# A change to a kernel

A Trainium2 kernel in raw Bass. Each change is traced through the code before it is run; then its result is given, and at the end why.

## The inputs

From the reference program:

~~~python
kernel_name = 'mk_gnn_resnorm_d1_gnn_r8_0c3a28'
_drawn_inputs = setup_inputs
def setup_inputs(seed: int=0):
    np.random.seed(seed)
    _w = jnp.asarray
    def _rec_inputs():
        import jax
        import jax.numpy as jnp
        _gk = jax.random.key(seed)
        x = -0.000202 + 1 * jax.random.normal(jax.random.fold_in(_gk, 1), (12500, 128), jnp.float32)
        src = jax.random.randint(jax.random.fold_in(_gk, 2), (200000,), 0, 12500, jnp.int32)
        dst = jnp.minimum((12500 * jax.random.uniform(jax.random.fold_in(_gk, 3), (200000,)) ** 2.0).astype(jnp.int32), 99999)
        _o = jnp.argsort(dst, stable=True)
        src = src[_o]
        dst = dst[_o]
        edge_attr_128 = 7.68618e-05 + 1.00005 * jax.random.normal(jax.random.fold_in(_gk, 11), (200000, 128), jnp.float32)
        return (x, src, dst, edge_attr_128)
    x, src, dst, edge_attr_128 = _rec_inputs()
    def _L0_gnn_setup():
        import jax, jax.numpy as jnp
        import numpy as np
        HIDDEN = 128
        HEADS = 8
        HEAD_DIM = HIDDEN // HEADS
        N_NODES = 6250
        N_EDGES = 62500
        key = jax.random.key(seed)
        ks = jax.random.split(key, 12)
        s = 1.0 / np.sqrt(HIDDEN)
        inp = {'edge_state': jax.random.normal(ks[0], (N_NODES, HIDDEN), jnp.float32), 'lg_edge_index': jax.random.randint(ks[1], (2, N_EDGES), 0, N_NODES, jnp.int64), 'angle_emb': jax.random.normal(ks[2], (N_EDGES, HIDDEN), jnp.float32), 'Wq': jax.random.normal(ks[3], (HIDDEN, HIDDEN), jnp.float32) * s, 'bq': jnp.zeros((HIDDEN,), jnp.float32), 'Wk': jax.random.normal(ks[4], (HIDDEN, HIDDEN), jnp.float32) * s, 'bk': jnp.zeros((HIDDEN,), jnp.float32), 'Wv': jax.random.normal(ks[5], (HIDDEN, HIDDEN), jnp.float32) * s, 'bv': jnp.zeros((HIDDEN,), jnp.float32), 'We': jax.random.normal(ks[6], (HIDDEN, HIDDEN), jnp.float32) * s, 'Wskip': jax.random.normal(ks[7], (HIDDEN, HIDDEN), jnp.float32) * s, 'bskip': jnp.zeros((HIDDEN,), jnp.float32), 'Wbeta': jax.random.normal(ks[8], (3 * HIDDEN, 1), jnp.float32) * s, 'ln_gamma': jnp.ones((HIDDEN,), jnp.float32), 'ln_beta': jnp.zeros((HIDDEN,), jnp.float32)}
        return inp
    _L0_gnn_all = _L0_gnn_setup()
    _L0_gnn_in = {k: v for k, v in _L0_gnn_all.items() if k in ('Wq', 'bq', 'Wk', 'bk', 'Wv', 'bv', 'We', 'Wskip', 'bskip', 'Wbeta', 'ln_gamma', 'ln_beta')}
    del _L0_gnn_all
    return {'x': x, 'src': src, 'dst': dst, 'edge_attr_128': edge_attr_128, 'L0_gnn_Wq': _L0_gnn_in['Wq'], 'L0_gnn_bq': _L0_gnn_in['bq'], 'L0_gnn_Wk': _L0_gnn_in['Wk'], 'L0_gnn_bk': _L0_gnn_in['bk'], 'L0_gnn_Wv': _L0_gnn_in['Wv'], 'L0_gnn_bv': _L0_gnn_in['bv'], 'L0_gnn_We': _L0_gnn_in['We'], 'L0_gnn_Wskip': _L0_gnn_in['Wskip'], 'L0_gnn_bskip': _L0_gnn_in['bskip'], 'L0_gnn_Wbeta': _L0_gnn_in['Wbeta'], 'L0_gnn_ln_gamma': _L0_gnn_in['ln_gamma'], 'L0_gnn_ln_beta': _L0_gnn_in['ln_beta']}
def setup_inputs(seed=0):
    import zlib
    import numpy as np
    out = dict(_drawn_inputs(seed))
    spreads = {'L0_gnn_bq': (0.0, 0.386),
     'L0_gnn_bk': (0.0, 0.8),
     'L0_gnn_bv': (0.0, 0.1),
     'L0_gnn_bskip': (0.0, 0.1),
     'L0_gnn_ln_gamma': (1.0, 0.2),
     'L0_gnn_ln_beta': (0.0, 0.1)}
    factors = {}
    for name, (base, spread) in spreads.items():
        noise = np.random.default_rng([zlib.crc32(name.encode()), seed]).standard_normal(out[name].shape)
        drawn = base * np.exp(spread * noise) if base else spread * noise
        out[name] = jnp.asarray(drawn.astype(out[name].dtype))
    for name, factor in factors.items():
        out[name] = (out[name] * factor).astype(out[name].dtype)
    return out
~~~

## The kernel

This version passes the check below. Parts that the changes do not touch are left out, as marked.

~~~python
import math
from contextlib import ExitStack
import concourse.bass as bass
from concourse import mybir
F32 = mybir.dt.float32
BF16 = mybir.dt.bfloat16
I32 = mybir.dt.int32
ALU = mybir.AluOpType
ACT = mybir.ActivationFunctionType
AX_X = mybir.AxisListType.X
RMAX = bass.bass_isa.ReduceOp.max
P = 128
H = 8
D = 16
C = H * D
N_NODES = 12500
N_EDGES = 200000
TILES_G = 4
EDGES_G = TILES_G * P
TILES_Q = 2 * TILES_G
PAIRS = 2 * -(-N_EDGES // (4 * EDGES_G))
GROUPS = 2 * PAIRS
TILES = GROUPS * TILES_G
EDGES = TILES * P
BLOCKS = 99
ROWS = BLOCKS * P
OUT_BLOCKS = 98
AC = C + H
PAIR = TILES_Q * P
FP = PAIRS // 2
FK = GROUPS // FP
LAG = 4
KEPT = 112
EPS = 1e-5
RANGE = 60.0
BIG = 1e30
TB = 3
TSLOTS = 3
ROUND = 4
KVQ_DMAS = 6
W_DMAS = 6
ZERO_DMAS = 11
ZERO_W = BLOCKS * AC // ZERO_DMAS
UNITS = OUT_BLOCKS // 2
ALL_UNITS = UNITS + 2
UW = 2 * P
CG = C + 1
STAGES = ("xr", "seen", "gate", "keep", "mix", "inv1", "off1", "unit", "turn", "bend", "back", "rows", "spread", "inv2",
          "off2", "norm", "out")
IN_LOOP = (0, 1, 1, 1, 2, 1, 1, 1, 1, 1, 2, 1, 2, 1, 1, 1, 2)
BEHIND = (0, 1, 1, 1, 1, 1, 1, 1, 1, 1, 1, 1, 1, 1, 1, 1, 2)
STEPS = PAIRS + 28
def plan():
    at, ready = {}, []
    p0 = 0
    for u in range(ALL_UNITS):
        if u < UNITS:
            done = PAIRS * math.sqrt(min(1.0, (u + 1) * UW / N_NODES))
            p0 = max(p0 + 1, math.ceil(done + 5.2))
            if p0 < PAIRS + 4:
                p0 += p0 % 2
            ready.append(min(GROUPS, 2 * p0 - 8))
        else:
            p0 += 1
        step = p0
        for stage, near, far in zip(STAGES, IN_LOOP, BEHIND):
            step += near if step + near <= PAIRS else far
            at.setdefault(stage, {}).setdefault(step, []).append(u)
    last = max(max(steps) for steps in at.values())
    assert last < STEPS and max(ready) == GROUPS
    return at, ready
def build(nc, xT, x, eaT, srcT, dstT, dst, edgeT, w, out):
    ctx = ExitStack()
    with ctx:
        def sb(name, shape, dt=F32):
            return ctx.enter_context(nc.sbuf_tensor(name, shape, dt))
        def ps(name, shape):
            return ctx.enter_context(nc.psum_tensor(name, shape, F32))
        def sem(name):
            return ctx.enter_context(nc.semaphore(name))
        kv_tab = nc.dram_tensor("kv_tab", (ROWS, 2 * C), F32).ap()
        q_tab = nc.dram_tensor("q_tab", (ROWS, C), F32).ap()
        sum_tab = nc.dram_tensor("sum_tab", (ROWS, AC), F32).ap()
        first_tab = nc.dram_tensor("first_tab", (GROUPS, AC), F32).ap()
        max_tab = nc.dram_tensor("max_tab", (ROWS, H), F32).ap()
        rel_row = nc.dram_tensor("rel_row", (1, EDGES), BF16).ap()
        e_ps = [ps(f"e_ps{u}", [P, 512]) for u in range(2)]
        q_ps = [ps(f"q_ps{u}", [P, 512]) for u in range(2)]
        sum_ps = [ps(f"sum_ps{u}", [P, 512]) for u in range(2)]
        max_ps = ps("max_ps", [P, 512])
        neg_ps = max_ps[:, 256:257]
        wt_ps = ps("wt_ps", [P, 512])
        row_id = wt_ps[:, 256:257]
        wt = wt_ps[:, 0:2 * TILES_Q * H].rearrange("p (a t h) -> p a t h", a=4, t=TILES_G)
        w_kvq = sb("w_kvq", [P, 3 * C])
        b_kvq = sb("b_kvq", [P, 3 * C])
        we = sb("we", [P, C])
        wskip = sb("wskip", [P, CG])
        skip_row = sb("skip_row", [1, CG])
        skip_junk = sb("skip_junk", [P, C])
        bskip = sb("bskip", [P, C])
# ... lines 102 to 123 left out
        lows = sb("lows", [P, PAIRS])
        spread = sb("spread", [P, 4])
        wide = sb("wide", [P, 1], I32)
        kv = sb("kv", [P, 4, TILES_G, 2 * C])
# ... lines 128 to 186 left out
        def part(*shape):
            size = 1
            for n in shape:
                size *= n
            view = logit[:, carve[0]:carve[0] + size]
            carve[0] += size
            if len(shape) == 1:
                return view
            names = ["a", "b", "c"][:len(shape)]
            return view.rearrange(f"p ({' '.join(names)}) -> p {' '.join(names)}", **dict(zip(names, shape)))
        ring = part(ROUND, TILES_Q * H)
        u_sum = part(4, 2, AC)
# ... lines 199 to 201 left out
        u_bent = part(3, 2, P)
        u_row = part(4, 2, C)
        u_junk = part(2, C)
        u_rz = part(8, 2, H)
# ... lines 206 to 263 left out
        hotne_ok = sem("hotne_ok")
        disten_ok = sem("disten_ok")
        negm_ok = sem("negm_ok")
        exp_ok = sem("exp_ok")
        denom_ok = sem("denom_ok")
        rowid_ok = sem("rowid_ok")
        sums_ok = sem("sums_ok")
        kve_ok = sem("kve_ok")
        prod_ok = sem("prod_ok")
        logit_ok = sem("logit_ok")
        top_ok = sem("top_ok")
        negp_ok = sem("negp_ok")
        max_ok = sem("max_ok")
        hoten_ok = sem("hoten_ok")
        wv_ok = sem("wv_ok")
        rows_st = [sem(f"rows_st{p}") for p in range(2)]
        load_free = sem("load_free")
        edge_ld = sem("edge_ld")
        gap_ok = sem("gap_ok")
        again_ok = sem("again_ok")
        put_ok = sem("put_ok")
        mask_ok = sem("mask_ok")
        lower_ok = sem("lower_ok")
        end_ok = sem("end_ok")
        negs_ok = sem("negs_ok")
        scales_ok = sem("scales_ok")
        firsts_ld = sem("firsts_ld")
        firsts_ok = sem("firsts_ok")
        base_ld = sem("base_ld")
        fix_mm = sem("fix_mm")
        fix_ok = sem("fix_ok")
        fix_st = sem("fix_st")
        sums_st = sem("sums_st")
        rows_ld = [sem(f"rows_ld{p}") for p in range(2)]
        rows_out = [sem(f"rows_out{p}") for p in range(2)]
        spot_ld = sem("spot_ld")
        spot_mm = sem("spot_mm")
        spot_ev = sem("spot_ev")
        spot_out = sem("spot_out")
        xr_mm = sem("xr_mm")
        turn_mm = sem("turn_mm")
        back_mm = sem("back_mm")
        xr_ev = sem("xr_ev")
        gexp_ok = sem("gexp_ok")
        keep_ok = sem("keep_ok")
        unit_ok = sem("unit_ok")
        bend_ok = sem("bend_ok")
        row_ev = sem("row_ev")
        norm_ok = sem("norm_ok")
        den_ok = sem("den_ok")
        rz_ok = sem("rz_ok")
        att_ok = sem("att_ok")
        score_ok = sem("score_ok")
        gden_ok = sem("gden_ok")
        beta_ok = sem("beta_ok")
        gate_ready = sem("gate_ready")
        mix_ok = sem("mix_ok")
        bn_ok = [sem(f"bn_ok{k}") for k in range(2)]
        mv_ok = [sem(f"mv_ok{k}") for k in range(2)]
        inv_ok = [sem(f"inv_ok{k}") for k in range(2)]
        log_ok = [sem(f"log_ok{k}") for k in range(2)]
        eps_ok = sem("eps_ok")
        off_ok = [sem(f"off_ok{k}") for k in range(2)]
        ident2_ok = sem("ident2_ok")
        h_ld = sem("h_ld")
        h_st = sem("h_st")
        h_pe = sem("h_pe")
        h_act = sem("h_act")
        h_dve = sem("h_dve")
# ... lines 333 to 348 left out
        sum_rows = sum_tab.rearrange("(b p) c -> p b c", p=P)
        out_rows = out.rearrange("(b p) c -> p b c", p=P)
        dst_line = dst.rearrange("(one e) -> one e", one=1)
        later_rows = sum_tab[1:ROWS, :]
# ... lines 353 to 356 left out
        G_OWN, G_EXP, G_WV, G_DVE = 4, 18, 20, 23
        H_DVE, H_ACT, H_PE = 14, 10, 3
        at, ready = plan()
        SPOT_STEP = [t for t, us in at["xr"].items() if UNITS in us][0]
        def due(stage, t):
            return at[stage].get(t, [])
        def height(u):
            return P if u < UNITS else FP
        def unit_sums(u):
            return u_sum[:, u % 4, :, :] if u < UNITS else base[:, 2 * (u - UNITS):2 * (u - UNITS) + 2, :]
        xr_to = sum_ps[0][:, AC:AC + 2 * CG].rearrange("p (k c) -> p k c", k=2)
        turn_to = sum_ps[1][:, AC:AC + UW].rearrange("p (k c) -> p k c", k=2)
# ... lines 369 to 371 left out
        def back_to(u):
            return late_to if back_step[u] >= PAIRS + 2 else turn_to
        @block.sync
        def _(sp):
# ... lines 376 to 379 left out
            def table_load(i, j):
                sp.dma_start(xt_buf[:, j, :], xT[:, bass.ds((i * TSLOTS + j) * (TB * P), TB * P)]
                             ).then_inc(xt_ld[j], 16)
            def table_store(i, j):
                sp.wait_ge(tab_ev, (i * TSLOTS + j + 1) * TB)
                rows = bass.ds((i * TSLOTS + j) * TB, TB)
                sp.dma_start(kv_rows[:, rows, :], tab_buf[:, j, :, 0:2 * C]).then_inc(tab_st[j], 16)
                sp.dma_start(q_rows[:, rows, :], tab_buf[:, j, :, 2 * C:3 * C]).then_inc(tab_st[j], 16)
# ... lines 388 to 414 left out
            def window(g):
                return sp.value_load(dst_all[0:1, g * TILES_G:g * TILES_G + 1], min_val=0, max_val=N_NODES)
            def load_edges(q):
                if q >= 2:
                    sp.wait_ge(e_ok, 2 * q - 2)
                sp.dma_start(ea[:, q % 2, :], eaT[:, q * PAIR:(q + 1) * PAIR]).then_inc(ea_ld[q % 2], 16)
            def load_row(q):
                if q >= 2:
                    sp.wait_ge(hotne_ok, 2 * q - 2)
                sp.dma_start(row_b[:, q % 2, :], rel_row[:, q * PAIR:(q + 1) * PAIR].to_broadcast([P, PAIR])
                             ).then_inc(row_ld[q % 2], 16)
            def load_queries(q):
                nodes = [window(2 * q + u) for u in range(2)]
                if q >= 2:
                    sp.wait_ge(q_ok, 2 * q - 2)
                    sp.sem_inc(load_free, 1)
                for u in range(2):
                    sp.dma_start(q_win[:, 2 * (q % 2) + u, :], q_tab[bass.ds(nodes[u], P), :]
                                 ).then_inc(qw_ld[q % 2], 16)
            def store(g):
                w0 = window(g)
                if g:
                    sp.wait_ge(sums_st, 16 * g)
                else:
                    sp.wait_ge(zero_st, 32)
                sp.sem_inc(store_free, 1)
                sp.wait_ge(sums_ok, g + 1)
                sp.dma_start(later_rows[bass.ds(w0, KEPT), :], sums[1:1 + KEPT, g % 4, :]).then_inc(sums_st, 16)
            def store_first(q):
                par = q % 2
                sp.dma_start(first_tab[2 * q:2 * q + 2, :].rearrange("(one u) c -> one u c", one=1),
                             sums[0:1, 2 * par:2 * par + 2, :]).then_inc(rows_st[par], 16)
            def load_firsts():
                for p in range(2):
                    sp.wait_ge(rows_st[p], 16 * (PAIRS // 2))
                sp.dma_start(firsts[:, :, :], first_tab.rearrange("(p k) c -> p k c", k=FK)).then_inc(firsts_ld, 16)
            def load_unit(u):
                sp.wait_ge(sums_st, 16 * ready[u])
                if u >= 4:
                    sp.wait_ge(mix_ok, u - 3)
                if u >= 8:
                    sp.wait_ge(back_mm, u - 7)
                if u >= 2:
                    sp.wait_ge(att_ok, u - 1)
                    sp.wait_ge(xr_mm, u - 1)
                sp.dma_start(u_sum[:, u % 4, :, :], sum_rows[:, 2 * u:2 * u + 2, :]).then_inc(rows_ld[u % 2], 16)
                sp.dma_start(u_xt[:, u % 8, :, :], xT[:, u * UW:(u + 1) * UW].rearrange("p (k c) -> p k c", k=2)
                             ).then_inc(rows_ld[u % 2], 16)
            def store_unit(u):
                sp.wait_ge(norm_ok, u + 1)
                sp.dma_start(out_rows[:, 2 * u:2 * u + 2, :], u_row[:, u % 4, :, :]).then_inc(rows_out[u % 2], 16)
            with sp.If(grouped):
                for q in range(2):
                    load_edges(q)
                    load_row(q)
                    load_queries(q)
                sp.wait_ge(zeros_ok, 1)
                for row in (0, ROWS - P):
                    sp.dma_start(sum_tab[row:row + P, :], zeros[:, 0:AC]).then_inc(zero_st, 16)
                load_row(2)
                for q in range(2, STEPS):
                    if q < PAIRS:
                        load_edges(q)
                    if 4 <= q < PAIRS + 4:
                        store(2 * q - 8)
                    if q < PAIRS:
                        load_queries(q)
                    if q + 1 < PAIRS:
                        load_row(q + 1)
                    if 4 <= q < PAIRS + 4:
                        store(2 * q - 7)
                        store_first(q - 4)
                    if q == PAIRS + 4:
                        load_firsts()
                    for u in due("xr", q):
                        if u < UNITS:
                            load_unit(u)
                    for u in due("out", q):
                        if u < UNITS:
                            store_unit(u)
                for p in range(2):
                    sp.wait_ge(rows_out[p], 16 * ((UNITS + 1 - p) // 2))
                sp.wait_ge(spot_out, 16 * FK)
            sp.wait_ge(wide_ok, 1)
            general = sp.value_load(wide[0:1, 0:1], min_val=0, max_val=1)
            with sp.If(general):
                for k in range(ZERO_DMAS):
                    sp.dma_start(sum_zero[:, k * ZERO_W:(k + 1) * ZERO_W], zeros[:, :]).then_inc(g_init, 16)
                sp.wait_ge(g_low_ok, 1)
                sp.dma_start(max_tab.rearrange("(p j) h -> p (j h)", p=P), g_low).then_inc(g_init, 16)
                def tile_load(t):
                    sp.dma_start(g_ea, eaT[:, bass.ds(t * P, P)]).then_inc(g_ld, 16)
                    sp.dma_start(g_dst, dst_line[:, bass.ds(t * P, P)].to_broadcast([P, P])).then_inc(g_ld, 16)
                tile_load(0)
                with sp.Fori(1, TILES) as t:
                    for k in range(2):
                        sp.wait_ge(g_io[k], 16 * t)
                    tile_load(t)
                sp.wait_ge(g_init, 16 * (ZERO_DMAS + 1))
                for k in range(2):
                    sp.wait_ge(g_io[k], 16 * TILES)
                with sp.Fori(0, OUT_BLOCKS) as b:
                    sp.dma_start(h_sum, sum_tab[bass.ds(b * P, P), :]).then_inc(h_ld, 16)
                    sp.dma_start(h_xt, xT[:, bass.ds(b * P, P)]).then_inc(h_ld, 16)
                    sp.wait_ge(h_act, H_ACT * b + H_ACT)
                    sp.sem_inc(store_free, 1)
                    sp.dma_start(out[bass.ds(b * P, P), :], h_row).then_inc(h_st, 16)
                    sp.wait_ge(h_st, 16 * b + 16)
                    sp.sem_inc(store_free, 1)
        @block.gpsimd
        def _(pool):
            pool.memset(zeros[:, :], 0.0).then_inc(zeros_ok, 1)
            pool.iota(iota_pn[:, :], [[-1, P]], base=0, channel_multiplier=1,
                      allow_small_or_imprecise_dtypes=True).then_inc(iota_ok, 1)
            pool.iota(iota_n[:, :], [[1, P]], base=0, channel_multiplier=0,
                      allow_small_or_imprecise_dtypes=True).then_inc(iota_ok, 1)
# ... lines 531 to 538 left out
            for j in range(TSLOTS):
                pool.wait_ge(tab_st[j], 32 * tab_rounds)
            def gather(q):
                par = q % 2
                for u in range(2):
                    s = 2 * par + u
                    if q >= 2:
                        pool.wait_ge(kve_ok, 2 * q + u - 3)
                    for t in range(TILES_G):
                        tile = (2 * q + u) * TILES_G + t
                        pool.indirect_dma_start(
                            out=kv[:, s, t, :], out_offset=None, in_=kv_tab[:, :],
                            in_offset=bass.IndirectOffsetOnAxis(ap=src_all[:, tile:tile + 1], axis=0),
                        ).then_inc(kv_ld[s], 16)
            with pool.If(grouped):
                pool.wait_ge(ix_ld, 16)
                for q in range(PAIRS):
                    gather(q)
                pool.wait_ge(kve_ok, GROUPS - 2)
                for k in range(FK):
                    pool.indirect_dma_start(
                        out=spot_x[:, k, :], out_offset=None, in_=x[:, :],
                        in_offset=bass.IndirectOffsetOnAxis(ap=edge_i[:, 0, k:k + 1], axis=0),
                    ).then_inc(spot_ld, 16)
                pool.wait_ge(sums_st, 16 * GROUPS)
                for k in range(FK):
                    pool.indirect_dma_start(
                        out=base[:, k, :], out_offset=None, in_=sum_tab[:, :],
                        in_offset=bass.IndirectOffsetOnAxis(ap=edge_i[:, 0, k:k + 1], axis=0),
                    ).then_inc(base_ld, 16)
            pool.wait_ge(wide_steps, 2)
            pool.partition_all_reduce(spread[:, 2:4], spread[:, 0:2], P, RMAX).then_inc(spread_ok, 1)
            with pool.If(grouped):
                pool.wait_ge(put_ok, 1)
                for p in range(2):
                    pool.wait_ge(rows_out[p], 16 * ((UNITS + 1 - p) // 2))
                for k in range(FK):
                    u = UNITS + k // 2
                    if k % 2 == 0:
                        pool.wait_ge(norm_ok, u + 1)
                    pool.indirect_dma_start(
                        out=out[:, :], out_offset=bass.IndirectOffsetOnAxis(ap=put_i[:, k:k + 1], axis=0),
                        in_=u_row[0:FP, u % 4, k % 2, :], in_offset=None, bounds_check=OUT_BLOCKS * P - 1, oob_is_err=False,
                    ).then_inc(spot_out, 16)
            pool.wait_ge(wide_ok, 1)
            general = pool.value_load(wide[0:1, 0:1], min_val=0, max_val=1)
            with pool.If(general):
                def tile_rows(t):
                    pool.sem_inc(g_go, 1)
                    pool.tensor_copy(g_idx[:, 0:1], src_all[:, bass.ds(t, 1)]).then_inc(g_idx_ok, 1)
                    pool.tensor_copy(g_idx[:, 1:2], dst_all[:, bass.ds(t, 1)]).then_inc(g_idx_ok, 1)
                    pool.wait_ge(g_idx_ok, 2 * t + 2)
                    pool.sem_inc(g_go, 1)
                    for k, (to, table, col) in enumerate(((g_kv, kv_tab, 0), (g_q, q_tab, 1), (g_old, sum_tab, 1),
                                                          (g_old_max[:, :], max_tab, 1))):
                        pool.indirect_dma_start(
                            out=to, out_offset=None, in_=table[:, :],
                            in_offset=bass.IndirectOffsetOnAxis(ap=g_idx[:, col:col + 1], axis=0),
                        ).then_inc(g_get[k], 16)
                    pool.wait_ge(g_dve, G_DVE * (t + 1))
                    pool.sem_inc(g_go, 1)
                    for k, (table, of) in enumerate(((sum_tab, g_new), (max_tab, g_max[:, :]))):
                        pool.indirect_dma_start(
                            out=table[:, :], out_offset=bass.IndirectOffsetOnAxis(ap=g_put[:, :], axis=0),
                            in_=of, in_offset=None, bounds_check=ROWS - 1, oob_is_err=False,
                        ).then_inc(g_io[k], 16)
                pool.wait_ge(ix_ld, 16)
                pool.wait_ge(g_init, 16 * (ZERO_DMAS + 1))
                tile_rows(0)
                with pool.Fori(1, TILES) as t:
# ... lines 609 to 612 left out
        def _(pe):
            pe.wait_ge(w_ok, 1)
            def table_step(i, j, reuse):
                pe.wait_ge(xt_ld[j], 16 * (i + 1))
                for b in range(TB):
                    if reuse:
                        pe.wait_ge(tab_ev, (i * TSLOTS + j - 1) * TB + b + 1)
                    pe.matmul(tab_banks[b][:, 0:3 * C], xt_buf[:, j, b * P:(b + 1) * P], w_kvq[:, :],
                              start=True, stop=True).then_inc(tab_mm, 1)
# ... lines 622 to 656 left out
            def top_row(q, par, copied=None):
                pe.wait_ge(top_ok, q + 1)
                if copied is not None:
                    pe.wait_ge(negp_ok, q)
                    pe.wait_ge(negm_ok, copied)
                pe.transpose(max_ps[0:1, 0:P], top[:, par:par + 1], ident[:, :]).then_inc(topT_ok, 1)
            def max_spread(q, par, read, copied=None):
                pe.wait_ge(max_ok, q + 2)
                pe.wait_ge(negp_ok, read)
                if copied is not None:
                    pe.wait_ge(negm_ok, copied)
                pe.matmul(neg_ps, ones_f[:, :], neg_max[:, par:par + 1], start=True, stop=True
                          ).then_inc(maxb_ok, 1)
            seen = {"xr": 0, "turn": 0, "back": 0}
            def project(u, t):
                m = height(u)
                if u < UNITS:
                    pe.wait_ge(rows_ld[u % 2], 32 * (u // 2 + 1))
                else:
                    pe.wait_ge(spot_ev, u - UNITS + 1)
                pe.wait_ge(sums_ok, min(2 * t - 3, GROUPS))
                if u:
# ... lines 679 to 682 left out
                mm.then_inc(xr_mm, 1)
                seen["xr"] = u + 1
            def turn_free(t):
                pe.wait_ge(sums_ok, min(2 * t - 2, GROUPS))
                if seen["turn"]:
                    pe.wait_ge(bend_ok, seen["turn"])
                if seen["back"]:
                    pe.wait_ge(row_ev, seen["back"])
            def turn(u, t):
                m = height(u)
                pe.wait_ge(unit_ok, u + 1)
                turn_free(t)
                for k in range(2):
                    mm = pe.transpose(turn_to[:, k, 0:m], u_mix[0:m, u % 3, k, :], ident[0:m, 0:m])
                mm.then_inc(turn_mm, 1)
                seen["turn"] = u + 1
# ... lines 699 to 710 left out
            def node_sums(q, par, u, first_use=False):
                g = 2 * q + u
                s = 2 * par + u
                if u == 0:
                    if seen["xr"]:
                        pe.wait_ge(xr_ev, seen["xr"])
                    for n in due("xr", q + 1):
                        project(n, q + 1)
                else:
                    if seen["turn"]:
                        pe.wait_ge(bend_ok, seen["turn"])
                    if seen["back"]:
                        pe.wait_ge(row_ev, seen["back"])
                    for n in due("turn", q + 1):
                        turn(n, q + 1)
                    for n in due("back", q + 1):
                        turn_back(n, q + 1)
                pe.wait_ge(hoten_ok, g + 1)
# ... lines 729 to 735 left out
                mm.then_inc(sum_ok, 1)
            def step(q, par, i, sums=True, first_use=False, last=False, top=True, spread=True):
                if sums:
                    for u in range(2):
                        node_sums(q - 1, 1 - par, u, first_use)
                if not last:
                    for u in range(2):
                        edge_part(q + 1, 1 - par, u, i + par, False)
                if not last:
                    for u in range(2):
                        q_spread(q + 1, 1 - par, u, i + par, False)
                if spread:
                    max_spread(q - LAG + 1, 1 - par, q - 1, q - LAG + 1)
                if top:
                    top_row(q - 1, 1 - par, min(max(q - LAG + 2, 1), PAIRS - LAG))
            with pe.If(grouped):
# ... lines 752 to 759 left out
                for u in range(2):
                    q_spread(1, 1, u, 0, False)
                step(1, 1, 0, first_use=True, top=False, spread=False)
                step(2, 0, 1, spread=False)
                step(3, 1, 1, spread=False)
                for i in range(1, rounds - 1):
                    for k in range(ROUND):
                        step(ROUND * i + k, k % 2, (ROUND // 2) * i + k // 2)
                for q in range(PAIRS - ROUND, PAIRS):
                    step(q, q % 2, q // 2, last=q == PAIRS - 1, spread=q - LAG + 1 < PAIRS - LAG)
                for u in range(2):
                    node_sums(PAIRS - 1, 1, u)
                top_row(PAIRS - 1, 1, PAIRS - LAG)
                max_spread(PAIRS - 1, 1, PAIRS, PAIRS - LAG)
                def fix_sums():
                    pe.wait_ge(mask_ok, 2 * FK + 2)
                    pe.wait_ge(prod_ok, GROUPS)
                    pe.wait_ge(firsts_ok, 2)
                    for k in range(FK):
                        for m in range(FK):
                            mm = pe.matmul(q_ps[k // 2][0:FP, (k % 2) * AC:(k % 2 + 1) * AC], alike[:, m, k:GROUPS:FK],
                                           firsts[:, m, :], start=(m == 0), stop=(m == FK - 1))
                        mm.then_inc(fix_mm, 1)
                def spot_turn():
                    pe.wait_ge(spot_ld, 16 * FK)
                    pe.wait_ge(kve_ok, GROUPS)
                    for k in range(FK):
                        mm = pe.transpose(spot_to[:, k, :], spot_x[:, k, :], ident[0:FP, 0:FP])
                    mm.then_inc(spot_mm, 1)
                for t in range(PAIRS + 1, STEPS):
                    for n in due("xr", t):
                        project(n, t)
                    for n in due("turn", t):
                        turn(n, t)
                    for n in due("back", t):
                        turn_back(n, t)
                    if t == SPOT_STEP - 3:
# ... lines 797 to 822 left out
        def _(act):
# ... lines 824 to 829 left out
            def edge_distance(q, u, first_use=False):
                g = 2 * q + u
                if not first_use:
                    act.wait_ge(hoten_ok, g - 1)
                for t in range(TILES_G):
                    last = act.activation(dist_en[:, u, t, :], iota_n[:, :], ACT.Abs,
                                          bias=neg_rel[:, bass.ds(g * TILES_G + t, 1)])
                last.then_inc(disten_ok, 1)
            def edge_one_hot(q, par, u, reuse):
                g = 2 * q + u
                act.wait_ge(disten_ok, g + 1)
                if reuse:
                    act.wait_ge(sum_ok, g - 3)
                act.activation(hot_en[:, 2 * par + u, :, :], dist_en[:, u, :, :], ACT.Relu, bias=1.0, scale=-1.0
                               ).then_inc(hoten_ok, 1)
            def maximum_out(m, cols):
                act.wait_ge(maxb_ok, m + 1)
                act.copy(used_b[:, cols], neg_ps).then_inc(negm_ok, 1)
# ... lines 848 to 850 left out
                if q:
                    act.wait_ge(wv_ok, 2 * q)
                act.wait_ge(hotne_ok, min(2 * q + 4, GROUPS))
                scores = ring[:, q % ROUND, :].rearrange("p (t h) -> p t h", h=H)
                act.activation(wt[:, 2 * par:2 * par + 2, :, :].rearrange("p a t h -> p (a t) h"), scores,
                               ACT.Exp, bias=used_b[:, q:q + 1]).then_inc(exp_ok, 1)
                if reuse:
                    act.wait_ge(sum_ok, 2 * q - 2)
                act.activation(wv[:, 2 * par:2 * par + 2, :, C:AC].rearrange("p a t h -> p (a t) h"), scores,
                               ACT.Exp, bias=used_b[:, q:q + 1]).then_inc(denom_ok, 1)
            def sums_out(q, par, u, i=None):
                g = 2 * q + u
                act.wait_ge(sum_ok, g + 1)
                if i is not None:
                    act.wait_ge(sums_st, 16 * (g - 3))
                    act.wait_ge(rows_st[par], 16 * i)
                act.copy(sums[:, 2 * par + u, :], sum_ps[u][:, 0:AC]).then_inc(sums_ok, 1)
            def see(u):
                m = height(u)
                act.wait_ge(xr_mm, u + 1)
                if u >= 3:
                    act.wait_ge(mix_ok, u - 2)
                act.copy(u_xr[0:m, u % 3, :, :], xr_to[0:m, :, :]).then_inc(xr_ev, 1)
            def bend(u):
                m = height(u)
                act.wait_ge(turn_mm, u + 1)
                if u >= 3:
                    act.wait_ge(back_mm, u - 2)
                act.activation(u_bent[:, u % 3, :, 0:m], turn_to[:, :, 0:m], ACT.Relu, bias=beta_ln[:, :], scale=gamma[:, :]
                               ).then_inc(bend_ok, 1)
            def fetch_rows(u):
                m = height(u)
                act.wait_ge(back_mm, u + 1)
                if u >= 4:
                    act.wait_ge(rows_out[u % 2], 16 * ((u - 4) // 2 + 1))
                act.copy(u_row[0:m, u % 4, :, :], back_to(u)[0:m, :, :]).then_inc(row_ev, 1)
            def gate_exp(u):
                m = height(u)
                act.wait_ge(xr_ev, u + 1)
                act.wait_ge(score_ok, u + 1)
                for k in range(2):
                    last = act.activation(u_gate[0:m, 1, u % 8, k:k + 1], u_gate[0:m, 0, u % 8, k:k + 1], ACT.Exp,
                                          scale=-1.0, bias=u_xr[0:m, u % 3, k, C:CG])
                last.then_inc(gexp_ok, 1)
            def keep(u):
                m = height(u)
                act.wait_ge(gate_ready, u + 1)
                for k in range(2):
                    last = act.mul(unit_sums(u)[0:m, k, 0:C], unit_sums(u)[0:m, k, 0:C], u_gate[0:m, 4, u % 8, k:k + 1])
                last.then_inc(keep_ok, 1)
            def inverse(u, which):
                m = height(u)
                s = 2 * (u % 8)
                act.wait_ge(mv_ok[which], u + 1)
                act.activation(u_log[0:m, which, u % 8, :], u_mv[0:m, which, s:s + 2, 1], ACT.Ln, bias=eps_b[0:m, :]
                               ).then_inc(log_ok[which], 1)
                act.wait_ge(log_ok[which], u + 1)
                act.activation(u_inv[0:m, which, u % 8, :], u_log[0:m, which, u % 8, :], ACT.Exp, scale=-0.5
                               ).then_inc(inv_ok[which], 1)
            def normal(u, which, rows, done):
                m = height(u)
                act.wait_ge(off_ok[which], u + 1)
                for k in range(2):
                    last = act.activation(rows[0:m, k, :], rows[0:m, k, :], ACT.Identity,
                                          bias=u_off[0:m, which, u % 8, k:k + 1], scale=u_inv[0:m, which, u % 8, k:k + 1])
                last.then_inc(done, 1)
            def banks_out(t):
                for u in due("seen", t):
                    see(u)
                for u in due("bend", t):
                    bend(u)
                for u in due("rows", t):
                    fetch_rows(u)
            def unit_part(t):
                for u in due("seen", t):
                    gate_exp(u)
                for u in due("keep", t):
                    keep(u)
                for u in due("inv1", t):
                    inverse(u, 0)
                for u in due("inv2", t):
                    inverse(u, 1)
                for u in due("unit", t):
                    normal(u, 0, u_mix[:, u % 3, :, :], unit_ok)
                for u in due("norm", t):
                    normal(u, 1, u_row[:, u % 4, :, :], norm_ok)
            def spot_out_of_bank():
                act.wait_ge(spot_mm, 1)
                for v in range(2):
                    u = UNITS + v
                    act.wait_ge(back_mm, u - 7)
                    act.copy(u_xt[:, u % 8, :, 0:FP], spot_to[:, 2 * v:2 * v + 2, :]).then_inc(spot_ev, 1)
            def step(q, par, i, first=None):
                stores = first is None or first >= 2
                if stores:
                    for u in range(2):
                        sums_out(q - 2, par, u, i - 1 if first is None else None)
                banks_out(q)
                if first is None and q > LAG:
                    maximum_out(q - LAG, slice(q, q + 1))
                edge_distance(q, 0, first == 0)
                edge_one_hot(q, par, 0, first is None or first >= 2)
                edge_distance(q, 1, first == 0)
                unit_part(q)
                if first == 0:
                    act.wait_ge(maxb_ok, 1)
                    act.copy(used_b[:, 0:LAG + 1], neg_ps.to_broadcast([P, LAG + 1])).then_inc(negm_ok, 1)
                weights(q, par, q - LAG + 1 if first is None else 1, first is None or first >= 2)
                edge_one_hot(q, par, 1, first is None or first >= 2)
            with act.If(grouped):
                for q in range(ROUND):
                    step(q, q % 2, 0, q)
                for i in range(1, rounds - 1):
                    for k in range(ROUND):
                        step(ROUND * i + k, k % 2, (ROUND // 2) * i + k // 2)
                for q in range(PAIRS - ROUND, PAIRS):
                    step(q, q % 2, q // 2)
                def end_scales():
                    act.wait_ge(maxb_ok, PAIRS - LAG + 1)
                    act.copy(neg_end[:, :], neg_ps).then_inc(end_ok, 1)
                    act.wait_ge(end_ok, 1)
                    act.wait_ge(negs_ok, 3)
                    act.activation(scales[:, :], negs[:, :], ACT.Exp, scale=-1.0, bias=neg_end[0:FP, :]
                                   ).then_inc(scales_ok, 1)
                for t in range(PAIRS, STEPS):
                    if t < PAIRS + 2:
                        for u in range(2):
# ... lines 978 to 1016 left out
        def _(dve):
# ... lines 1018 to 1025 left out
            def table_round(i, reuse=True):
                for j in range(TSLOTS):
                    if reuse:
                        dve.wait_ge(tab_st[j], 32 * i)
                    for b in range(TB):
                        dve.wait_ge(tab_mm, (i * TSLOTS + j) * TB + b + 1)
                        dve.tensor_tensor(tab_buf[:, j, b, :], tab_banks[b][:, 0:3 * C], b_kvq[:, :],
                                          ALU.add).then_inc(tab_ev, 1)
# ... lines 1034 to 1117 left out
            def logits(q, par, u):
                g = 2 * q + u
                dve.wait_ge(prod_ok, g + 1)
                if q >= ROUND:
                    dve.wait_ge(denom_ok, q - ROUND + 1)
                dve.tensor_reduce(ring[:, q % ROUND, u * (TILES_G * H):(u + 1) * (TILES_G * H)],
                                  prod[:, u, :].rearrange("p (h d) -> p h d", d=D), AX_X, ALU.add).then_inc(logit_ok, 1)
            def pair_top(q, par, reuse=True):
                dve.wait_ge(logit_ok, 2 * q + 2)
                if reuse:
                    dve.wait_ge(topT_ok, q - 1)
                dve.tensor_reduce(top[:, par:par + 1], ring[:, q % ROUND, :], AX_X,
                                  ALU.max).then_inc(top_ok, 1)
                dve.tensor_reduce(lows[:, bass.ds(q, 1)], ring[:, q % ROUND, :], AX_X,
                                  ALU.min, negate=True).then_inc(lows_ok, 1)
            def pair_max(q, par, spread):
                dve.wait_ge(topT_ok, q + 1)
                dve.wait_ge(max_ok, q + 1)
                dve.tensor_reduce(neg_pair[:, :], max_ps[0:1, 0:P], AX_X, ALU.max, negate=True).then_inc(negp_ok, 1)
                dve.wait_ge(negp_ok, q + 1)
                if spread is not None:
                    dve.wait_ge(maxb_ok, spread)
                dve.tensor_tensor(neg_max[:, par:par + 1], neg_max[:, 1 - par:2 - par], neg_pair[:, :],
                                  ALU.min).then_inc(max_ok, 1)
# ... lines 1142 to 1151 left out
            def node_one_hot(q, par, u, i, reuse=True):
                g = 2 * q + u
                if u == 0:
                    dve.wait_ge(row_ld[par], 16 * (i + 1))
                if reuse:
                    dve.wait_ge(q_ok, g - 3)
                dve.tensor_tensor(hot_ne[:, 2 * par + u, :], row_b[:, par, u * EDGES_G:(u + 1) * EDGES_G],
                                  row_id.to_broadcast([P, EDGES_G]), ALU.is_equal).then_inc(hotne_ok, 1)
            def attention(u):
                m = height(u)
                rows = unit_sums(u)
                if u < UNITS:
                    dve.wait_ge(rows_ld[u % 2], 32 * (u // 2 + 1))
                else:
                    dve.wait_ge(fix_ok, FK)
                dve.tensor_scalar(u_rz[0:m, u % 8, :, :], rows[0:m, :, C:AC], 1e-30, None, ALU.max).then_inc(den_ok, 1)
                dve.wait_ge(den_ok, u + 1)
                dve.reciprocal(u_rz[0:m, u % 8, :, :], u_rz[0:m, u % 8, :, :]).then_inc(rz_ok, 1)
                dve.wait_ge(rz_ok, u + 1)
                by_head = rows[0:m, :, 0:C].rearrange("p k (h d) -> p k h d", d=D)
                dve.tensor_tensor(by_head, by_head, u_rz[0:m, u % 8, :, :].unsqueeze(3).to_broadcast([m, 2, H, D]),
                                  ALU.mult).then_inc(att_ok, 1)
                dve.wait_ge(att_ok, u + 1)
                if u:
                    dve.wait_ge(score_ok, u)
                for k in range(2):
                    last = dve.tensor_tensor_reduce(u_junk[0:m, k, :], rows[0:m, k, 0:C], w_out[0:m, :], 1.0, 0.0, ALU.mult,
                                                    ALU.add, u_gate[0:m, 0, u % 8, k:k + 1])
                last.then_inc(score_ok, 1)
            def gate(u):
                m = height(u)
                dve.wait_ge(gexp_ok, u + 1)
                dve.tensor_scalar(u_gate[0:m, 2, u % 8, :], u_gate[0:m, 1, u % 8, :], 1.0, None, ALU.add).then_inc(gden_ok, 1)
                dve.wait_ge(gden_ok, u + 1)
                dve.reciprocal(u_gate[0:m, 3, u % 8, :], u_gate[0:m, 2, u % 8, :]).then_inc(beta_ok, 1)
                dve.wait_ge(beta_ok, u + 1)
                dve.tensor_scalar(u_gate[0:m, 4, u % 8, :], u_gate[0:m, 3, u % 8, :], -1.0, 1.0, ALU.mult, ALU.add
                                  ).then_inc(gate_ready, 1)
            def statistics(u, which, rows):
                m = height(u)
                s = 2 * (u % 8)
                for k in range(2):
                    last = dve.bn_stats(u_bn[0:m, which, s + k, :], rows[0:m, k, :])
                last.then_inc(bn_ok[which], 1)
                dve.wait_ge(bn_ok[which], u + 1)
                for k in range(2):
                    last = dve.bn_aggr(u_mv[0:m, which, s + k, :], u_bn[0:m, which, s + k, :])
                last.then_inc(mv_ok[which], 1)
            def offset(u, which):
                m = height(u)
                s = 2 * (u % 8)
                dve.wait_ge(inv_ok[which], u + 1)
                dve.scalar_tensor_tensor(u_off[0:m, which, u % 8, :], u_mv[0:m, which, s:s + 2, 0], -1.0,
                                         u_inv[0:m, which, u % 8, :], ALU.mult, ALU.mult).then_inc(off_ok[which], 1)
            def mix(u):
                m = height(u)
                dve.wait_ge(keep_ok, u + 1)
                if u >= 3:
                    dve.wait_ge(turn_mm, u - 2)
                for k in range(2):
                    last = dve.scalar_tensor_tensor(u_mix[0:m, u % 3, k, :], u_xr[0:m, u % 3, k, 0:C],
                                                    u_gate[0:m, 3, u % 8, k:k + 1], unit_sums(u)[0:m, k, 0:C],
                                                    ALU.mult, ALU.add)
                last.then_inc(mix_ok, 1)
                dve.wait_ge(mix_ok, u + 1)
                statistics(u, 0, u_mix[:, u % 3, :, :])
            def row_spread(u):
                dve.wait_ge(row_ev, u + 1)
                statistics(u, 1, u_row[:, u % 4, :, :])
            def unit_part(t):
                for u in due("gate", t):
                    gate(u)
                for u in due("off1", t):
                    offset(u, 0)
                for u in due("off2", t):
                    offset(u, 1)
                for u in due("mix", t):
                    mix(u)
                for u in due("spread", t):
                    row_spread(u)
                for u in due("xr", t):
                    attention(u)
            def step(q, par, i, first=None, ahead=True):
                reuse = first is None or first >= 2
                for u in range(2):
                    keys_values(q, par, u, i, reuse)
                for u in range(2):
                    products(q, par, u, first == 0)
                for u in range(2):
                    logits(q, par, u)
                pair_top(q, par, reuse)
                if first is None or first >= 3:
                    pair_max(q - 2, par, q - 3 if first is None else None)
                if first == 0:
                    pair_max(0, 0, None)
                for u in range(2):
                    weighted(q, par, u, reuse)
                if ahead:
                    for u in range(2):
                        node_one_hot(q + 2, par, u, i + 1)
                unit_part(q)
            with dve.If(grouped):
                dve.tensor_copy(row_id, part_id[:, :]).then_inc(rowid_ok, 1)
                dve.wait_ge(rowid_ok, 1)
                for q in range(2):
                    for u in range(2):
                        node_one_hot(q, q, u, 0, False)
                for k in range(FK):
                    dve.tensor_scalar(alike[:, k, :], first_b[0:FP, :], edge_f[:, 0, k:k + 1], None, ALU.is_equal
                                      ).then_inc(mask_ok, 1)
                    dve.tensor_scalar(lower[:, k, :], first_b[0:FP, :], edge_f[:, 0, k:k + 1], BIG, ALU.is_ge,
                                      ALU.mult).then_inc(mask_ok, 1)
                for c in range(2):
                    dve.tensor_scalar(own[:, c, :], pair_id[:, :], float(c), None, ALU.is_equal).then_inc(mask_ok, 1)
                for q in range(ROUND):
                    step(q, q % 2, q // 2, q)
                for i in range(1, rounds - 1):
                    for k in range(ROUND):
                        step(ROUND * i + k, k % 2, (ROUND // 2) * i + k // 2)
                for q in range(PAIRS - ROUND, PAIRS):
                    step(q, q % 2, q // 2, ahead=q + 2 < PAIRS)
                pair_max(PAIRS - 2, 0, PAIRS - LAG)
                pair_max(PAIRS - 1, 1, PAIRS - LAG)
                def own_scales():
# ... lines 1276 to 1285 left out
                    dve.wait_ge(lows_ok, PAIRS)
                    dve.tensor_reduce(spread[:, 1:2], lows[:, :], AX_X, ALU.max).then_inc(wide_steps, 1)
                def scale_firsts():
                    dve.wait_ge(scales_ok, 1)
                    dve.wait_ge(firsts_ld, 16)
                    for c in range(2):
                        dve.tensor_scalar(firsts[:, 2 * c:2 * c + 2, :], firsts[:, 2 * c:2 * c + 2, :], scales[:, c:c + 1],
                                          None, ALU.mult).then_inc(firsts_ok, 1)
                    dve.wait_ge(end_ok, 1)
                    dve.tensor_scalar(spread[:, 0:1], neg_end[:, :], -1.0, None, ALU.mult).then_inc(wide_steps, 1)
                def fix_base():
                    dve.wait_ge(base_ld, 16 * FK)
                    for k in range(FK):
                        dve.wait_ge(fix_mm, k + 1 if k % 2 else k + 2)
                        dve.scalar_tensor_tensor(base[:, k, :], base[:, k, :], scales[:, 2 + k:3 + k],
                                                 q_ps[k // 2][0:FP, (k % 2) * AC:(k % 2 + 1) * AC], ALU.mult, ALU.add
                                                 ).then_inc(fix_ok, 1)
                for t in range(PAIRS, STEPS):
                    if t == PAIRS + 1:
                        own_scales()
# ... lines 1306 to 1310 left out
            with dve.Else():
                dve.memset(spread[:, 0:2], BIG).then_inc(wide_steps, 2)
            dve.wait_ge(spread_ok, 1)
            dve.tensor_tensor(spread[:, 0:1], spread[:, 2:3], spread[:, 3:4], ALU.add).then_inc(wide_steps, 1)
            dve.wait_ge(wide_steps, 3)
            dve.tensor_scalar(wide[:, :], spread[:, 0:1], RANGE, 0.0, ALU.is_le, ALU.is_equal).then_inc(wide_ok, 1)
            dve.wait_ge(wide_ok, 1)
            general = dve.value_load(wide[0:1, 0:1], min_val=0, max_val=1)
            def general_tile(t):
                done = [0]
                def link(ins):
                    done[0] += 1
                    ins.then_inc(g_dve, 1)
                    dve.wait_ge(g_dve, G_DVE * t + done[0])
# ... lines 1325 to 1370 left out
                    def tied(ins, k):
                        ins.then_inc(h_dve, 1)
                        dve.wait_ge(h_dve, H_DVE * b + k)
# ... lines 1374 to 1397 left out
_WEIGHTS = ("Wq", "bq", "Wk", "bk", "Wv", "bv", "We", "Wskip", "bskip", "Wbeta", "ln_gamma", "ln_beta")
def kernel(**inputs):
# ... lines 1400 to 1422 left out
    for name in _WEIGHTS:
        a = np.ascontiguousarray(inputs["L0_gnn_" + name])
        arrays["w_" + name] = a.reshape(-1) if name == "Wbeta" else a
    nc = bacc.Bacc("TRN2", target_bir_lowering=False, num_devices=1)
    aps = {n: nc.dram_tensor(n, a.shape, mybir.dt.from_np(a.dtype), kind="ExternalInput").ap()
           for n, a in arrays.items()}
    out = nc.dram_tensor("out", (OUT_BLOCKS * P, C), F32, kind="ExternalOutput").ap()
# ... lines 1430 to 1434 left out
~~~

## The check

Each version is built for the chip and then run in the instruction-level simulator with its race detector on. The run must end, and the outputs must be finite and agree with the reference within bounds. A version can fail by a data race, a semaphore race, a deadlock, NaN or inf, wrong values, a read of memory that it has not written, or a refusal by the build. The simulator fills memory that was never written with NaN and refuses most reads of bytes that still belong to an earlier tile.

## Change 1, to the kernel above

~~~diff
--- before.py
+++ after.py
@@ -47,9 +47,8 @@
 CG = C + 1
 STAGES = ("xr", "seen", "gate", "keep", "mix", "inv1", "off1", "unit", "turn", "bend", "back", "rows", "spread", "inv2",
           "off2", "norm", "out")
-IN_LOOP = (0, 1, 1, 1, 2, 1, 1, 1, 1, 1, 2, 1, 2, 1, 1, 1, 2)
-BEHIND = (0, 1, 1, 1, 1, 1, 1, 1, 1, 1, 1, 1, 1, 1, 1, 1, 2)
-STEPS = PAIRS + 28
+DELTAS = (0, 1, 0, 1, 0, 1, 0, 1, 1, 1, 0, 1, 0, 1, 0, 1, 1)
+STEPS = PAIRS + 20
 def plan():
     at, ready = {}, []
     p0 = 0
@@ -63,8 +62,8 @@
         else:
             p0 += 1
         step = p0
-        for stage, near, far in zip(STAGES, IN_LOOP, BEHIND):
-            step += near if step + near <= PAIRS else far
+        for stage, delta in zip(STAGES, DELTAS):
+            step += delta
             at.setdefault(stage, {}).setdefault(step, []).append(u)
     last = max(max(steps) for steps in at.values())
     assert last < STEPS and max(ready) == GROUPS
@@ -295,7 +294,7 @@
         fix_st = sem("fix_st")
         sums_st = sem("sums_st")
         rows_ld = [sem(f"rows_ld{p}") for p in range(2)]
-        rows_out = [sem(f"rows_out{p}") for p in range(2)]
+        rows_out = [sem(f"rows_out{p}") for p in range(4)]
         spot_ld = sem("spot_ld")
         spot_mm = sem("spot_mm")
         spot_ev = sem("spot_ev")
@@ -462,7 +461,7 @@
                              ).then_inc(rows_ld[u % 2], 16)
             def store_unit(u):
                 sp.wait_ge(norm_ok, u + 1)
-                sp.dma_start(out_rows[:, 2 * u:2 * u + 2, :], u_row[:, u % 4, :, :]).then_inc(rows_out[u % 2], 16)
+                sp.dma_start(out_rows[:, 2 * u:2 * u + 2, :], u_row[:, u % 4, :, :]).then_inc(rows_out[u % 4], 16)
             with sp.If(grouped):
                 for q in range(2):
                     load_edges(q)
@@ -492,8 +491,8 @@
                     for u in due("out", q):
                         if u < UNITS:
                             store_unit(u)
-                for p in range(2):
-                    sp.wait_ge(rows_out[p], 16 * ((UNITS + 1 - p) // 2))
+                for p in range(4):
+                    sp.wait_ge(rows_out[p], 16 * ((UNITS + 3 - p) // 4))
                 sp.wait_ge(spot_out, 16 * FK)
             sp.wait_ge(wide_ok, 1)
             general = sp.value_load(wide[0:1, 0:1], min_val=0, max_val=1)
@@ -570,8 +569,8 @@
             pool.partition_all_reduce(spread[:, 2:4], spread[:, 0:2], P, RMAX).then_inc(spread_ok, 1)
             with pool.If(grouped):
                 pool.wait_ge(put_ok, 1)
-                for p in range(2):
-                    pool.wait_ge(rows_out[p], 16 * ((UNITS + 1 - p) // 2))
+                for p in range(4):
+                    pool.wait_ge(rows_out[p], 16 * ((UNITS + 3 - p) // 4))
                 for k in range(FK):
                     u = UNITS + k // 2
                     if k % 2 == 0:
@@ -882,7 +881,7 @@
                 m = height(u)
                 act.wait_ge(back_mm, u + 1)
                 if u >= 4:
-                    act.wait_ge(rows_out[u % 2], 16 * ((u - 4) // 2 + 1))
+                    act.wait_ge(rows_out[u % 4], 16 * (u // 4))
                 act.copy(u_row[0:m, u % 4, :, :], back_to(u)[0:m, :, :]).then_inc(row_ev, 1)
             def gate_exp(u):
                 m = height(u)
@@ -1219,6 +1218,10 @@
                 dve.wait_ge(row_ev, u + 1)
                 statistics(u, 1, u_row[:, u % 4, :, :])
             def unit_part(t):
+                for u in due("spread", t):
+                    row_spread(u)
+                for u in due("xr", t):
+                    attention(u)
                 for u in due("gate", t):
                     gate(u)
                 for u in due("off1", t):
@@ -1227,10 +1230,6 @@
                     offset(u, 1)
                 for u in due("mix", t):
                     mix(u)
-                for u in due("spread", t):
-                    row_spread(u)
-                for u in due("xr", t):
-                    attention(u)
             def step(q, par, i, first=None, ahead=True):
                 reuse = first is None or first >= 2
                 for u in range(2):
~~~

### Trace

1. The diff, hunk by hunk.
- `IN_LOOP`/`BEHIND` become one `DELTAS`, and `STEPS` falls from PAIRS+28 to PAIRS+20. This touches every loop over STEPS and every `due(...)` but xr's and seen's.
- `plan()` adds `delta` without the PAIRS test.
- `rows_out` grows from 2 to 4 semaphores.
- `store_unit` increments `rows_out[u % 4]`.
- The final waits of sync and pool run over 4 semaphores with `(UNITS + 3 - p) // 4`.
- `fetch_rows` waits `rows_out[u % 4] >= 16 * (u // 4)`.
- The vector `unit_part` moves `row_spread` and `attention` ahead of gate, offset and mix.

2. Constants. EDGES_G = 512, so PAIRS = 2*ceil(200000/2048) = 2*98 = 196 and GROUPS = 392. FP = 98, FK = 4, UNITS = 49, ALL_UNITS = 51. STEPS was 224 and is now 216.

3. Stage offsets from p0, by prefix sums of DELTAS: xr 0, seen 1, gate 1, keep 2, mix 2, inv1 3, off1 3, unit 4, turn 5, bend 6, back 6, rows 7, spread 7, inv2 8, off2 8, norm 9, out 10.
DELTAS has 17 entries for 17 stages, so zip drops nothing.

4. Does the assert `last < STEPS` hold? For u = 48, (49*256)/12500 = 1.0035, so done = 196 and p0 = max(previous+1, ceil(201.2) = 202).
For u = 47, sqrt(12288/12500) = 0.99148, done = 194.33, and ceil(199.53) = 200. PAIRS+4 = 200, so p0 is not below it and no parity is added.
For u = 46, sqrt(12032/12500) = 0.98110, done = 192.30, and ceil(197.50) = 198, which is even. So u47 = 200, u48 = 202, u49 = 203 and u50 = 204.
The last `out` is 214 < 216. `ready` for u48 is min(392, 396) = 392. The assert holds.

5. Parity in the loop. While p0 < 200, p0 is even. With even p0, xr is even, turn is odd (p0+5) and back is even (p0+6).
Spacing between units: early, u0 has done = 196*sqrt(0.02048) = 28.05, ceil(33.25) = 34. u1: 39.67, ceil(44.87) = 45, so 46. u2: 48.58, giving 54. Late gaps are about 2 steps: near u46, d(done) is about 2.05. Units can therefore come every 2 steps.

6. PE, one step. `node_sums(q-1, ., u=0)` runs project due q; `node_sums(u=1)` runs turn due q, then back due q. In PE step q, `node_sums(q - 1, ...)` uses `due("xr", q)`.
ACT step t runs `banks_out(t)`: seen, bend, rows; then `unit_part(t)`: gate_exp, keep, inverse, normal. The vector engine runs spread, xr, gate, off1, off2, mix.

7. Same-step chains that cross engines:
- seen and gate at p0+1: ACT see, then gate_exp; DVE gate waits `gexp_ok`. Forward only.
- keep and mix at p0+2: DVE mix waits `keep_ok`; keep waits `gate_ready` from p0+1.
- inv1 and off1 at p0+3: ACT inverse waits `mv_ok` from mix at p0+2; DVE offset waits `inv_ok`.
- bend and back at p0+6: PE back needs bend of ACT at the same step; bend needs turn at p0+5.
- rows and spread at p0+7: ACT fetch_rows waits `back_mm` (p0+6); DVE spread waits `row_ev`.
- inv2 and off2 at p0+8.

8. Is there a cycle in step q through `turn_back` at p0+6? In PE step q, back of q sits in `node_sums(q-1, u=1)`, ahead of `edge_part(q+1)` and `q_spread(q+1)`. It waits on ACT bend in ACT step q, which sits in `banks_out(q)`.
ACT step q runs `sums_out(q-2, ., u)` first, needing `sum_ok >= 2(q-2)+u+1`, from PE node_sums(q-2), which is PE step q-1. That is earlier, so it is met. Bend waits `turn_mm` from PE step q-1 and `back_mm >= u-2`. Then `back` may run: up to it, PE step q waits in ACT step q on nothing behind `banks_out(q)`. No cycle on these lines.

9. Does ACT `banks_out(q)` wait on something in PE step q? `see` at p0+1 waits `xr_mm >= u+1`, from PE step p0, and for u >= 3 `mix_ok >= u-2`: mix of u-3, an older unit. With spacing 2, u-3's mix is at p0-6+2, long before. fetch_rows waits `back_mm`, earlier step, plus rows_out.
When turn of another unit and back share a step: turn is odd and back even in the loop, so no.

10. PE project at `due("xr", q)` waits `xr_ev >= seen["xr"]`, the previous see at its p0+1 <= q-1. It also waits `sums_ok >= 2t-3`, with t = q: group 2q-4, made in ACT step q at the head (`sums_out(q-2, u=0)`). ACT reaches that after PE step q-1. No cycle.
`turn` waits `sums_ok >= 2t-2`, also the head of ACT step q, and `unit_ok >= u+1`, from ACT normal in step p0+4 = t-1. Fine. turn_back's body is left out; its bank order cannot be read.

11. node_sums in PE step q, u = 1, first waits `bend_ok >= seen["turn"]` and `row_ev >= seen["back"]`. For q = p0+6, `seen["turn"]` is u+1 (from p0+5), so bend(u) in ACT step q: satisfied as in step 8. For q = p0+7, `row_ev >= u+1` needs fetch_rows in ACT step q, in banks_out(q), which needs `rows_out[u % 4] >= 16*(u // 4)`.
For u = 4: 16, so store_unit(0). Sync stores u0 at step p0(0)+10 = 44, and fetch_rows(4) is at p0(4)+7. p0(4): done 62.72, ceil 67.92 = 68; step 75. Fine. Late, spacing 2: u-4's out is at p0-8+10 = p0+2 before p0+7. Fine.

12. Does DVE in step q wait on anything that PE step q blocks? DVE step q runs keys_values etc. for pair q, from PE edge_part(q), issued in PE step q-1. `pair_max(q-2)` waits `topT_ok >= q-1`, from top_row(q-2), in PE step q-1. So DVE unit_part(q) is reached. In it, spread at p0+7 waits ACT banks_out(q): fine. `attention(u)` waits `rows_ld` at xr's own step q.

13. Attention is now ahead of gate/mix. Sync load_unit(u) at step p0 waits `sums_st >= 16*ready[u]` = 2p0-8, i.e. groups up to 2p0-9. Sync step p0 has stored 2p0-8 and 2p0-7 already. It also waits `mix_ok >= u-3`, `back_mm >= u-7`, `att_ok >= u-1` and `xr_mm >= u-1`: all older units. With spacing 2, mix of u-4 is at p0-6. Closed inside the loop.
At the tail, DVE in step t runs attention(u) before mix of an older unit due at t. Load_unit(48) at 202 needs mix of u44, done. Attention(49) at 203 waits `fix_ok >= 4`; fix_base's place is partly left out, around `own_scales` at PAIRS+1.

14. Question: does fix_base fall in DVE step 203 before unit_part(203)? Lines 1306 to 1310 hide it. It depends on pool's gathers of `base`, which wait `sums_st >= 16*392`. Sync store(391) is at q = 199, so that arrives without units. The spots' p0 (203, 204) are set by unchanged code, and `SPOT_STEP` is 203. But the mix of u48 (204) now follows attention(50) (204); attention(50) needs only fix_ok, which does not need mix 48 on any printed line. `fix_sums` waits `firsts_ok`, `prod_ok` and `mask_ok`.

15. Spots on ACT: `spot_out_of_bank` waits `back_mm >= u-7`: 42 and 43, i.e. units 41 and 42. u42: sqrt(11008/12500) = 0.93842, 183.93, ceil 189.13 = 190; back 196. spot_turn is at 200. Fine.
project(49) at 203 waits `spot_ev`. `spot_to` is hidden, and no delta moves p0.

16. Tail back-bank choice: `back_to(u)` takes `late_to` if `back_step[u] >= PAIRS+2`. Formerly IN_LOOP put back at p0+11; now p0+6, computed presumably from `at`. For u46 back is 204, u45 (p0 = 196: 0.97061*196 = 190.24, ceil 195.44) 202, u44 (p0 = 194) 200, u43 (p0 = 192) 198, u42 196. So u43 (198) uses `late_to`.
turn at tail: u43 at 197, u44 at 199, u45 201, u46 203, u47 205, u48 207, u49 208, u50 209. back: u47 206, u48 208, u49 209, u50 210. In step 208 PE runs turn(49), then back(48), where back(48) needs bend(48), ACT step 208, and turn(49) calls turn_free, waiting `bend_ok >= seen["turn"] = 49`.
bend(48) waits turn_mm 49 (step 207): met. Then turn(49), then back(48) into late_to. ACT step 208: bend(48) before fetch(47) (no rows at 208: u47 rows 207, u48 209). Step 209: PE turn(50) waits bend 50 (bend(49), ACT 209) and `row_ev >= 49` (fetch_rows(48), ACT 209). ACT 209 bends 49 then fetches 48. No cycle.

17. fetch_rows at the spots: u49 waits `rows_out[1] >= 16*12` = 192, u = 1,5,...,45: 12 stores, with store(45) at 206; u49 rows at 210. u50 waits `rows_out[2] >= 192`, stores up to 46 (208); rows at 211. Final counts: p=0: 52//4 = 13 (0..48); p=1..3: 12. Total 49. Correct. Each same-slot store is ordered after the fetch that waits for the previous one, so a semaphore has at most one store in flight: u's store waits norm_ok, after fetch_rows(u), after store(u-4) landed.

18. Store order on pairs formerly: with two semaphores the stores of two slots shared one. Now removed. Closed.

19. `rows_ld[u % 2]`: two DMAs of 16 each, u and u+2 sharing. load_unit(u) waits `att_ok >= u-1` and `xr_mm >= u-1`: unit u-2 consumed, both loads landed. Fine.

20. Buffers. u_xr, u%3: see(u) waits mix_ok u-2, mix of u-3; gate_exp of u-3 precedes. u_mix u%3: mix(u) waits `turn_mm >= u-2`; normal writes follow. u_bent: bend waits back_mm. u_gate column u%8: attention(u) against unit u-8 readers; attention(u) waits rows_ld(u), itself gated on `mix_ok >= u-3`, which follows keep and gates. u_junk: `score_ok >= u`. u_off, u_inv, u_mv at u%8: statistics(u) against offset(u-8), by a later unit's `inv_ok`, which ACT issues after normal(u-8) has waited for `off_ok`; normal(u-8, 1) on ACT reads u_off[u-8], written by offset(u,1), which waits inv_ok[1] >= u+1, after ACT's fetch and inverse.

21. u_bn, u_mv with DVE order changed: row_spread uses `which` 1, mix uses 0; separate columns. offset(u,1) in step p0+8 after statistics in p0+7, through mv_ok and ACT. Correct.

22. ACT unit_part order in one step: gate_exp, keep, inv1, inv2, unit, norm. gate_exp(u) at p0+1 waits `score_ok >= u+1` from attention at DVE step p0. ACT unit_part(q) sits before `weights(q)`, and DVE step q's `weighted` needs weights(q). So anything ACT unit_part(q) waits for in DVE step q's unit_part would deadlock.
gate_exp needs DVE p0, earlier. keep needs gate at p0+1, earlier. inverse(0) at p0+3 needs mix at p0+2; normal at p0+4 needs off1 at p0+3; inv2 at p0+8 needs spread p0+7; norm at p0+9 needs off2 p0+8. All earlier by one step. Closed.

23. But DVE p0's attention waits a load that sync issues in its step p0, after `load_row(q+1)` needing `hotne_ok >= 2q` and `store(2q-7)` needing `sums_ok` at 2q-6 (ACT step q-1). `ready` is unchanged: that load waits stores up to 2p0-9, already passed. ACT step p0+1 blocked on it is only delay.
Sync `store_unit(u)` at p0+10 waits norm at ACT p0+9. Sync step q precedes needs of step q on other engines: load_queries(q) and load_edges(q) are issued before it; load_row(q+1) also. Sync at q waiting ACT q-1 is then safe if ACT q-1 needs only loads up to q. PE step q-1 does edge_part(q): issued. Vector node_one_hot(q+1) in step q-1 needs load_row(q+1), issued in sync step q ahead of store_unit. Closed.

24. Weighing: every delta of 1 covers an ACT wait on DVE, every delta of 0 runs PE→ACT→DVE or ACT→PE forward in a step. Riskiest is back at bend's own step, closed by bend's place in `banks_out`, before any wait on PE step q. The hidden body of turn_back and the `late_to` bank leave a residue. The forecast is a pass.

Verdict before the run: it passes the check (chance of passing: 77 in 100).

### Result

The version passed the check. It also gave the right result on a Trainium2 chip.

## Why change 1 passed

A near version failed with a semaphore race:

~~~text
SemaphoreRace: Activation (I-39317) waits for semaphore $182 rows_out1 >= 352, which can be met by SP (I-14897) (incremented it to 352) and also by SP (I-14901) (incremented it to 368): on hardware the wait may pass after either.
~~~

From that version to this one:

~~~diff
--- before.py
+++ after.py
@@ -295,5 +295,5 @@
         sums_st = sem("sums_st")
         rows_ld = [sem(f"rows_ld{p}") for p in range(2)]
-        rows_out = [sem(f"rows_out{p}") for p in range(2)]
+        rows_out = [sem(f"rows_out{p}") for p in range(4)]
         spot_ld = sem("spot_ld")
         spot_mm = sem("spot_mm")
@@ -462,5 +462,5 @@
             def store_unit(u):
                 sp.wait_ge(norm_ok, u + 1)
-                sp.dma_start(out_rows[:, 2 * u:2 * u + 2, :], u_row[:, u % 4, :, :]).then_inc(rows_out[u % 2], 16)
+                sp.dma_start(out_rows[:, 2 * u:2 * u + 2, :], u_row[:, u % 4, :, :]).then_inc(rows_out[u % 4], 16)
             with sp.If(grouped):
                 for q in range(2):
@@ -492,6 +492,6 @@
                         if u < UNITS:
                             store_unit(u)
-                for p in range(2):
-                    sp.wait_ge(rows_out[p], 16 * ((UNITS + 1 - p) // 2))
+                for p in range(4):
+                    sp.wait_ge(rows_out[p], 16 * ((UNITS + 3 - p) // 4))
                 sp.wait_ge(spot_out, 16 * FK)
             sp.wait_ge(wide_ok, 1)
@@ -570,6 +570,6 @@
             with pool.If(grouped):
                 pool.wait_ge(put_ok, 1)
-                for p in range(2):
-                    pool.wait_ge(rows_out[p], 16 * ((UNITS + 1 - p) // 2))
+                for p in range(4):
+                    pool.wait_ge(rows_out[p], 16 * ((UNITS + 3 - p) // 4))
                 for k in range(FK):
                     u = UNITS + k // 2
@@ -882,5 +882,5 @@
                 act.wait_ge(back_mm, u + 1)
                 if u >= 4:
-                    act.wait_ge(rows_out[u % 2], 16 * ((u - 4) // 2 + 1))
+                    act.wait_ge(rows_out[u % 4], 16 * (u // 4))
                 act.copy(u_row[0:m, u % 4, :, :], back_to(u)[0:m, :, :]).then_inc(row_ev, 1)
             def gate_exp(u):
~~~

The near version failed where a `u_row` slot is reused. `fetch_rows(47)` may overwrite its slot only after `store_unit(43)` has landed. The new `DELTAS` put the norm of unit 45 at step 205 (196 + 9) and `fetch_rows(47)` at 207 (200 + 7), so `store_unit(45)` can be issued before that wait.

In the near version both stores increment `rows_out[1]`. By recount, the wait of 352 belongs to unit 47: store 43 brings the count to 352 and store 45 to 368, which are the message's numbers.

The old schedule put both the norm of unit 45 and `fetch_rows(47)` at 211. `banks_out` stands before `unit_part` in the printed `step`, likely also in the left-out tail. If so, store 45 could not start before the wait.

Here `then_inc(rows_out[u % 4], 16)` and `act.wait_ge(rows_out[u % 4], 16 * (u // 4))` give each slot its own count. Unit 47 waits for 176, the eleventh store on `rows_out[3]`, unit 43's. The next increment there is store 47, which needs `norm_ok` and so follows this fetch.

The deciding rule is the message's: a wait must not be one that can also be met by an increment it did not count, unless that increment is ordered after the wait or after the increments it counted. The Trainium skill's DMA page agrees: one semaphore per in-flight slot, since completions of two DMAs can mix.

The trace in hindsight. The forecast was right. Steps 17 and 18 decide it: counts 13, 12, 12, 12, and at most one store in flight per semaphore.
False steps:
- Step 16, "Formerly IN_LOOP put back at p0+11": its prefix sum is p0+12 (`BEHIND` gives p0+10).
- Step 23, "ACT step q-1" for `sums_ok` at 2q-6: group 2q-7 leaves in `sums_out(q-4)`, ACT step q-2.
- Step 24, "every delta of 1 covers an ACT wait on DVE": keep, inv1, unit, inv2 and norm do, and so does seen, whose `gate_exp` waits `score_ok`; bend and rows wait on PE, turn is PE on ACT, out is sync on ACT. Its riskiest place, back, is not where the near version failed.

Steps 10, 14, 15 and 16 rested on left-out lines; the pass settles those doubts for the simulator, the chip run its result.

To carry over. When a schedule of pipeline stages is shortened, recheck each DMA completion semaphore shared by several buffer slots: see whether a later slot's store can now start before the wait for an earlier one and before that earlier one has landed, and if so count per slot.
